# Redistribution of the score PSUM banks between the row-max pass and the exponential pass of attention

A Trainium2 kernel in raw Bass, reviewed for correctness before it was run.

## The reference

~~~python
import numpy as np
import jax
import jax.numpy as jnp
def _softmax(x, axis=-1):
    return jax.nn.softmax(x, axis=axis)
def _gelu(x):
    return jax.nn.gelu(x, approximate=True)
def _silu(x):
    return jax.nn.silu(x)
def _sigmoid(x):
    return jax.nn.sigmoid(x)
def _layernorm(x, axis=-1, eps=1e-05):
    m = jnp.mean(x, axis=axis, keepdims=True)
    v = jnp.var(x, axis=axis, keepdims=True)
    return (x - m) / jnp.sqrt(v + eps)
def _scatter_add(tgt, idx, src, axis=0):
    return tgt.at[idx].add(src)
def _segment_sum(src, seg, n):
    return jax.ops.segment_sum(src, seg, n)
kernel_name = 'mk_adaln_d1_jaxref_r8_812131'
def setup_inputs(seed: int=0):
    np.random.seed(seed)
    _w = jnp.asarray
    def _L0_attn_setup():
        import jax, jax.numpy as jnp
        import numpy as np
        DIM = 128
        HEADS = 16
        HEAD_DIM = DIM // HEADS
        def apply_rope(x):
            B, S, H, D = x.shape
            half = D // 2
            freqs = 1.0 / 10000.0 ** (jnp.arange(half, dtype=jnp.float32) / half)
            pos = jnp.arange(S, dtype=jnp.float32)
            angles = pos[:, None] * freqs[None, :]
            sin = jnp.sin(angles)[None, :, None, :]
            cos = jnp.cos(angles)[None, :, None, :]
            x1, x2 = (x[..., :half], x[..., half:])
            return jnp.concatenate([x1 * cos - x2 * sin, x1 * sin + x2 * cos], axis=-1)
        key = jax.random.key(seed)
        ks = jax.random.split(key, 5)
        x = jax.random.normal(ks[0], (2, 256, DIM), dtype=jnp.float32)
        s = 1.0 / np.sqrt(DIM)
        qkv_w = jax.random.uniform(ks[1], (3 * DIM, DIM), minval=-s, maxval=s, dtype=jnp.float32)
        qkv_b = jax.random.uniform(ks[2], (3 * DIM,), minval=-s, maxval=s, dtype=jnp.float32)
        proj_w = jax.random.uniform(ks[3], (DIM, DIM), minval=-s, maxval=s, dtype=jnp.float32)
        proj_b = jax.random.uniform(ks[4], (DIM,), minval=-s, maxval=s, dtype=jnp.float32)
        return {'x': x, 'qkv_w': qkv_w, 'qkv_b': qkv_b, 'proj_w': proj_w, 'proj_b': proj_b}
    _L0_attn_in = _L0_attn_setup()
    def _L0_ffn_setup():
        import jax, jax.numpy as jnp
        import numpy as np
        NUM_EXPERTS = 160
        TOP_K = 8
        ROUTED_SCALE = 2.5
        HIDDEN = 128
        INTER = 64
        key = jax.random.key(seed)
        ks = jax.random.split(key, 7)
        B, S = (1, 256)
        return {'hidden_states': jax.random.normal(ks[0], (B, S, HIDDEN), dtype=jnp.float32), 'router_w': jax.random.normal(ks[1], (NUM_EXPERTS, HIDDEN), dtype=jnp.float32) * 0.02, 'expert_bias': jnp.zeros((NUM_EXPERTS,), dtype=jnp.float32), 'w_gate': jax.random.normal(ks[2], (NUM_EXPERTS, INTER, HIDDEN), dtype=jnp.float32) * 0.02, 'w_down': jax.random.normal(ks[3], (NUM_EXPERTS, HIDDEN, INTER), dtype=jnp.float32) * 0.02, 'w_gate_shared': jax.random.normal(ks[4], (INTER, HIDDEN), dtype=jnp.float32) * 0.02, 'w_down_shared': jax.random.normal(ks[5], (HIDDEN, INTER), dtype=jnp.float32) * 0.02}
    _L0_ffn_in = _L0_ffn_setup()
    _L0_c = _w((lambda *s: np.random.randn(*s).astype(np.float32) * 0.05)(16, 128))
    _L0_wmod = _w((lambda *s: np.random.randn(*s).astype(np.float32) * 0.05)(128, 6 * 128) * 128 ** (-0.5))
    _d = {'L0_attn_x': _L0_attn_in['x'], 'L0_attn_qkv_w': _L0_attn_in['qkv_w'], 'L0_attn_qkv_b': _L0_attn_in['qkv_b'], 'L0_attn_proj_w': _L0_attn_in['proj_w'], 'L0_attn_proj_b': _L0_attn_in['proj_b'], 'L0_ffn_router_w': _L0_ffn_in['router_w'], 'L0_ffn_expert_bias': _L0_ffn_in['expert_bias'], 'L0_ffn_w_gate': _L0_ffn_in['w_gate'], 'L0_ffn_w_down': _L0_ffn_in['w_down'], 'L0_ffn_w_gate_shared': _L0_ffn_in['w_gate_shared'], 'L0_ffn_w_down_shared': _L0_ffn_in['w_down_shared'], 'L0_c': _L0_c, 'L0_wmod': _L0_wmod}
    _x0 = _d['L0_attn_x']
    _d['L0_attn_x'] = jax.random.normal(jax.random.fold_in(jax.random.key(seed), 1), (16, 512, 128), dtype=_x0.dtype)
    del _x0
    return _d
def reference(L0_attn_x, L0_attn_qkv_w, L0_attn_qkv_b, L0_attn_proj_w, L0_attn_proj_b, L0_ffn_router_w, L0_ffn_expert_bias, L0_ffn_w_gate, L0_ffn_w_down, L0_ffn_w_gate_shared, L0_ffn_w_down_shared, L0_c, L0_wmod):
    def _L0_attn_ref(x, qkv_w, qkv_b, proj_w, proj_b):
        import jax, jax.numpy as jnp
        import numpy as np
        DIM = 128
        HEADS = 16
        HEAD_DIM = DIM // HEADS
        def apply_rope(x):
            B, S, H, D = x.shape
            half = D // 2
            freqs = 1.0 / 10000.0 ** (jnp.arange(half, dtype=jnp.float32) / half)
            pos = jnp.arange(S, dtype=jnp.float32)
            angles = pos[:, None] * freqs[None, :]
            sin = jnp.sin(angles)[None, :, None, :]
            cos = jnp.cos(angles)[None, :, None, :]
            x1, x2 = (x[..., :half], x[..., half:])
            return jnp.concatenate([x1 * cos - x2 * sin, x1 * sin + x2 * cos], axis=-1)
        B, S, D = x.shape
        qkv = x @ qkv_w.T + qkv_b
        q, k, v = jnp.split(qkv, 3, axis=-1)
        q = q.reshape(B, S, HEADS, HEAD_DIM)
        k = k.reshape(B, S, HEADS, HEAD_DIM)
        v = v.reshape(B, S, HEADS, HEAD_DIM)
        q = apply_rope(q)
        k = apply_rope(k)
        scale = 1.0 / np.sqrt(HEAD_DIM)
        attn = jnp.einsum('bqhd,bkhd->bhqk', q, k) * scale
        mask = jnp.triu(jnp.ones((S, S), dtype=bool), k=1)
        attn = jnp.where(mask[None, None], -1000000000.0, attn)
        attn = jax.nn.softmax(attn, axis=-1)
        out = jnp.einsum('bhqk,bkhd->bqhd', attn, v).reshape(B, S, D)
        return out @ proj_w.T + proj_b
    def _L0_ffn_ref(hidden_states, router_w, expert_bias, w_gate, w_down, w_gate_shared, w_down_shared):
        import jax, jax.numpy as jnp
        import numpy as np
        NUM_EXPERTS = 160
        TOP_K = 8
        ROUTED_SCALE = 2.5
        HIDDEN = 128
        INTER = 64
        B, S, H = hidden_states.shape
        x = hidden_states.reshape(-1, H)
        T = x.shape[0]
        logits = x @ router_w.T + expert_bias[None, :]
        probs = jax.nn.sigmoid(logits)
        top_w, top_idx = jax.lax.top_k(probs, TOP_K)
        top_w = top_w / (jnp.sum(top_w, axis=-1, keepdims=True) + 1e-09)
        top_w = top_w * ROUTED_SCALE
        combine = jnp.zeros((T, NUM_EXPERTS), dtype=x.dtype)
        combine = combine.at[jnp.arange(T)[:, None], top_idx].set(top_w)
        h1 = jax.nn.silu(jnp.einsum('th,eih->eti', x, w_gate))
        h1w = h1 * combine.T[:, :, None]
        routed = jnp.einsum('eti,ehi->th', h1w, w_down)
        shared = jax.nn.silu(x @ w_gate_shared.T) @ w_down_shared.T
        return (routed + shared).reshape(B, S, H)
    x = L0_attn_x
    mod = (_silu(L0_c) @ L0_wmod).reshape(L0_c.shape[0], 6, 1, -1)
    sa, ca, ga, sb, cb, gb = (mod[:, 0], mod[:, 1], mod[:, 2], mod[:, 3], mod[:, 4], mod[:, 5])
    ga = (2 * (ga >= 0) - 1) * jnp.maximum(jnp.abs(ga), 0.25)
    gb = (2 * (gb >= 0) - 1) * jnp.maximum(jnp.abs(gb), 0.25)
    h = _layernorm(x, axis=-1) * (1 + ca) + sa
    x = x + ga * _L0_attn_ref(h, L0_attn_qkv_w, L0_attn_qkv_b, L0_attn_proj_w, L0_attn_proj_b)
    h = _layernorm(x, axis=-1) * (1 + cb) + sb
    x = x + gb * _L0_ffn_ref(h, L0_ffn_router_w, L0_ffn_expert_bias, L0_ffn_w_gate, L0_ffn_w_down, L0_ffn_w_gate_shared, L0_ffn_w_down_shared)
    return x
_drawn_inputs = setup_inputs
def setup_inputs(seed=0):
    import zlib
    import numpy as np
    out = dict(_drawn_inputs(seed))
    spreads = {'L0_ffn_expert_bias': (0.0, 0.8)}
    factors = {'L0_attn_qkv_w': 5.559,
     'L0_attn_qkv_b': 6.662,
     'L0_attn_proj_w': 4.401,
     'L0_attn_proj_b': 4.331,
     'L0_ffn_router_w': 8.0,
     'L0_ffn_w_gate': 8.0,
     'L0_ffn_w_down': 8.0,
     'L0_ffn_w_gate_shared': 8.0,
     'L0_ffn_w_down_shared': 8.0,
     'L0_c': 3.022,
     'L0_wmod': 2.897}
    for name, (base, spread) in spreads.items():
        noise = np.random.default_rng([zlib.crc32(name.encode()), seed]).standard_normal(out[name].shape)
        drawn = base * np.exp(spread * noise) if base else spread * noise
        out[name] = jnp.asarray(drawn.astype(out[name].dtype))
    for name, factor in factors.items():
        out[name] = (out[name] * factor).astype(out[name].dtype)
    return out
~~~

## The kernel before

This version passed the check below.

Parts that the change does not touch are left out, as marked.

~~~python
from contextlib import ExitStack
import concourse.bass as bass
import concourse.mybir as mybir
from concourse.alu_op_type import AluOpType as ALU
F32, BF16, I32, U32 = mybir.dt.float32, mybir.dt.bfloat16, mybir.dt.int32, mybir.dt.uint32
ACT = mybir.ActivationFunctionType
AX = mybir.AxisListType
P = 128
NB, S, D = 16, 512, 128
NT = S // P
H, HD = 16, 8
NE, TOPK, INTER = 160, 8, 64
NPAGE = NE + NB * S * TOPK // P
GRP = 4
NGRP = NPAGE // GRP
PCOL = -(-NPAGE // P)
SLOTS = 8
MAXROW = 48
Q_RUNS = ((0, (0, 0, 0)), (3, (1, 1)), (5, (2,)))
K_RUNS = ((0, (0, 1, 2)), (3, (0, 1)), (5, (0,)))
EPS = 1e-5
SCALE = 1.0 / HD ** 0.5
NEG = -3.0e38
WROW = INTER + D
TAKEN = float(2 ** 18)
TILES = 8
DEEP = 8
AHEAD = 4
SWITCH = 56
PUTS = 68
# ... lines 31 to 42 left out
def merge(*streams):
    timed = []
    for order, (steps, start, end, *lag) in enumerate(streams):
        share = (end - start) / len(steps)
        for k, step in enumerate(steps):
            for j, (name, f) in enumerate(step.items()):
                at = start + share * (k + 0.5 + j * (lag[0] if lag else 0.9) / max(len(step) - 1, 1))
                timed.append((at, order, k, j, {name: f}))
    return [t[-1] for t in sorted(timed, key=lambda t: t[:4])]
def run(eng_name, eng, steps):
# ... lines 53 to 55 left out
def build(nc, x, wts, brow, wexp, wds, const, constb, restb, out):
    with ExitStack() as ctx:
        def sb(name, shape, dt=F32):
            return ctx.enter_context(nc.sbuf_tensor(name, shape, dt))
        def sem(name):
            return ctx.enter_context(nc.semaphore(name))
        qd = nc.dram_tensor("q_stacks", (NB, 2, 64, 8 * S), BF16, kind="Internal").ap()
        kd = nc.dram_tensor("k_stacks", (NB, 2, 64, 8 * S), BF16, kind="Internal").ap()
        pages = nc.dram_tensor("pages", (NPAGE * P, D), F32, kind="Internal").ap()
        results = nc.dram_tensor("results", (NPAGE * P, D), F32, kind="Internal").ap()
        eb_d = nc.dram_tensor("eb_parts", (1, 3 * NE), BF16, kind="Internal").ap()
        ends_d = nc.dram_tensor("page_ends", (1, NB * NE), F32, kind="Internal").ap()
        table_d = nc.dram_tensor("page_table", (PCOL * P,), I32, kind="Internal").ap()
        nw = wts.shape[1]
        w_all = sb("w_all", [P, nw])
        col = {}
        at = 0
        for name, width in (("wq", D), ("wqr", D), ("wk", D), ("wkr", D), ("wv", D), ("wp", D), ("rw", NE),
                            ("wmod", 6 * D), ("cT", NB), ("wgs", INTER), ("bq", 1), ("bqr", 1), ("bk", 1),
                            ("bkr", 1), ("bp", 1), ("bv", 1)):
            col[name] = w_all[:, at:at + width]
            at += width
        assert at == nw
        eb_row = sb("eb_row", [1, NE])
        eb_part = sb("eb_part", [3, NE], BF16)
# ... lines 81 to 88 left out
        mask_w = cb_all[:, 6 * P:10 * P]
        masked = sb("masked", [P, 2, S], BF16)
        ones_row = sb("ones_row", [1, P])
        zero_row = sb("zero_row", [1, NE])
# ... lines 93 to 103 left out
        vh = sb("vh", [P, NB, S])
        qm = sb("qm", [P, 2, 2, S], BF16)
        km = sb("km", [P, 2, 2, S], BF16)
        qe = sb("qe", [P, 2, 2, S], BF16)
        ke = sb("ke", [P, 2, 2, S], BF16)
        prob = sb("prob", [P, 20, S])
        v_ext = sb("v_ext", [P, NT, H, 32])
        stat = sb("stat", [P, NT, 6])
# ... lines 112 to 129 left out
        onT, att = on_att[:, 0, :], on_att[:, 1, :]
        stat2 = sb("stat2", [P, NT, 6])
        mv2 = sb("mv2", [P, NT, 2])
        var2 = sb("var2", [P, NT])
        rstd2 = sb("rstd2", [P, NT])
        xn2 = sb("xn2", [P, NT, D])
        h2T = sb("h2T", [P, S])
        h2 = sb("h2", [P, NT, D])
        logit = sb("logit", [P, NT, NE])
        free_rows = sb("free_rows", [P, GRP, D])
        logit_cut = on_att[:, :, :].rearrange("p a t -> p (a t)")[:, 0:NT * NE].rearrange("p (t k) -> p t k", k=NE)
        chosen = sb("chosen", [P, NT, NE], BF16)
        v8 = sb("v8", [P, NT, TOPK])
        i8 = sb("i8", [P, NT, TOPK], U32)
        j8 = sb("j8", [P, NT, TOPK], U32)
        hit = sb("hit", [P, NT, TOPK, TOPK])
        pos8 = sb("pos8", [P, NT, TOPK])
        sg = sb("sg", [P, NT, TOPK])
        sg_sum = sb("sg_sum", [P, NT])
        pos_s = sb("pos_s", [P, NT * TOPK], U32)
        pos_all = sb("pos_all", [P, NB, NT * TOPK], U32)
        wts_all = sb("wts_all", [P, NB, NT * TOPK])
        step_p = sb("step_p", [P, 2, NE])
        place = xn2[:, :, :].rearrange("p t d -> p (t d)")[:, 0:2 * NE].rearrange("p (t k) -> p t k", k=NE)
        junk = on_att[:, :, :].rearrange("p a t -> p (a t)").bitcast(BF16)[:, 0:TOPK * NE] \
            .rearrange("p (k e) -> p k e", k=TOPK)
        page_bc = sb("page_bc", [P, 2, NE])
        rows = sb("rows", [1, 2, 2, NE])
        filled = sb("filled", [1, NE], BF16)
        fill = sb("fill", [1, NE])
        total = sb("total", [1, NE])
        newp_i = sb("newp_i", [1, NE], I32)
        newp = sb("newp", [1, NE])
        endp = sb("endp", [1, 2, NE])
        curd = sb("curd", [1, NE])
        bank = [ctx.enter_context(nc.psum_tensor(f"bank{i}", [P, 512], F32)) for i in range(8)]
        MX, ST, PV, MA, MB = bank[0:2], bank[2:5], bank[5], bank[6], bank[7]
        s_const, s_x, s_zero, s_set, s_zfill, s_rest = (
            sem(n) for n in ("s_const", "s_x", "s_zero", "s_set", "s_zfill", "s_rest"))
        s_modd, s_modp, s_moda = sem("s_modd"), sem("s_modp"), sem("s_moda")
        s_eb, s_ebd = sem("s_eb"), sem("s_ebd")
        pre_d = Events(sem("pre_d"), ["stats", "aggr", "var", "xn", "q_a", "q_b", "q", "k_a", "k_b", "k"])
        pre_g = Events(sem("pre_g"), ["rstd", "q_rest", "q_3", "k_rest", "k_3"])
        pre_a = Events(sem("pre_a"), ["hT", "q_1", "q_2", "k_1", "v", "k_2"])
        pre_p = Events(sem("pre_p"), ["T", "q_a", "q_b", "k_a", "k_b", "v"])
        s_store = {"q": sem("s_store_q"), "k": sem("s_store_k")}
        s_mxp, s_mxd = sem("s_mxp"), sem("s_mxd")
        fin_d = Events(sem("fin_d"), ["m1", "rest", "m2", "m3"])
        s_finp, s_fina, s_mstore = sem("s_finp"), sem("s_fina"), sem("s_mstore")
        s_ldm = [sem(f"s_ldm{c}") for c in range(4)]
        s_lde = [sem(f"s_lde{c}") for c in range(4)]
        s_exp, s_exa = sem("s_exp"), sem("s_exa")
        s_pv, s_ov, s_ot, s_rd, s_on, s_vx = (sem(n) for n in ("s_pv", "s_ov", "s_ot", "s_rd", "s_on", "s_vx"))
        post_p = Events(sem("post_p"), ["onT", "proj", "attT", "h2T", "log0", "log1", "cnt", "bc", "z0", "z1", "h2"])
        post_a = Events(sem("post_a"), ["onT", "att", "h2T", "h2T_keep", "log0", "log1", "sig", "bc", "h2"])
        post_d = Events(sem("post_d"), ["x1", "stats", "aggr", "var", "xn", "v8", "i8", "cut", "chosen",
                                        "w1", "w2", "w3", "w4", "w5", "total", "newp_i", "newp", "endp", "curd0", "jump", "filled", "fill",
                                        "curd1", "curd2", "open",
                                        "step0", "zs0", "place0", "pos0", "at0", "step1", "zs1", "place1", "pos1", "at1",
                                        "pos_s", "pos_all", "wts", "same"])
        post_g = Events(sem("post_g"), ["rstd", "hit", "four", "two", "wts"])
        s_scat = sem("s_scat")
        s_ends = sem("s_ends")
        s_tab, s_tabd, s_pos = sem("s_tab"), sem("s_tabd"), sem("s_pos")
        SETDONE = 7
        eb_all = logit[0:1, 0:2, :].rearrange("p t k -> p (t k)").bitcast(BF16)[:, 0:3 * NE]
        eb_cut = [eb_all[:, k * NE:(k + 1) * NE] for k in range(3)]
        eb_left = logit[0:1, 2, :]
        def plain_rows(e, n):
            for w, d in enumerate((qd, kd)):
                e.dma_start(d[bass.ds(n, 1), :, MAXROW:64].rearrange("o a r (g t) -> (r g) (o a) t", t=S),
                            rest_rows[:, w:w + 1, :].broadcast_to([P, 2, S])).then_inc(s_rest, 16)
        setup = [
# ... lines 203 to 227 left out
            {"act": lambda e: [e.wait_ge(s_const, 96),
                               e.activation(sig_c[:, :], col["cT"], ACT.Exp, scale=-1.0).then_inc(s_moda, 1)]},
            {"dve": lambda e: [e.wait_ge(s_moda, 1),
                               e.tensor_scalar(sig_c[:, :], sig_c[:, :], 1.0, None, ALU.add).then_inc(s_modd, 1),
# ... lines 232 to 235 left out
            {"pe": lambda e: [e.wait_ge(s_modd, 3),
                              [e.matmul(MA[:, j * NB:(j + 1) * NB], col["wmod"][:, j * D:(j + 1) * D], silu_c[:, :],
                                        start=True, stop=True) for j in range(6)],
                              e.matmul(MA[:, 6 * NB:6 * NB + 1], col["wp"], col["bv"],
                                       start=True, stop=True).then_inc(s_modp, 1)]},
            {"dve": lambda e: [
                e.wait_ge(s_modp, 1),
                e.tensor_copy(mod[:, :, :], MA[:, 0:6 * NB].rearrange("p (j n) -> p j n", n=NB)).then_inc(s_modd, 1),
                e.wait_ge(s_modd, 4),
                e.tensor_scalar(gsign[:, :, :], mod[:, 2::3, :], 0.0, 2.0, ALU.is_ge, ALU.mult).then_inc(s_modd, 1),
                e.tensor_scalar(gneg[:, :, :], mod[:, 2::3, :], -1.0, 0.25, ALU.mult, ALU.max).then_inc(s_modd, 1),
                e.wait_ge(s_modd, 6),
                e.tensor_tensor(gabs[:, :, :], mod[:, 2::3, :], gneg[:, :, :], ALU.max).then_inc(s_modd, 1),
                e.wait_ge(s_modd, 7),
                e.scalar_tensor_tensor(out=mod[:, 2::3, :], in0=gsign[:, :, :], scalar=-1.0, in1=gabs[:, :, :],
                                       op0=ALU.add, op1=ALU.mult).then_inc(s_modd, 1),
                e.tensor_scalar(mod[:, 1::3, :], mod[:, 1::3, :], 1.0, None, ALU.add).then_inc(s_modd, 1),
                e.tensor_scalar(bpv[:, :], MA[:, 6 * NB:6 * NB + 1], col["bp"], None, ALU.add).then_inc(s_modd, 1),
                e.wait_ge(s_modd, 10),
                e.tensor_scalar(ga_bp[:, :], mod[:, 2, :], bpv[:, 0:1], None, ALU.mult).then_inc(s_modd, 1),
# ... lines 256 to 268 left out
        MODDONE = 11
# ... lines 270 to 279 left out
        ZG = 4
        Z0 = (NE // GRP + S * TOPK // P // GRP) // ZG
        ZN = S * TOPK // P // GRP // ZG
# ... lines 283 to 290 left out
        def pre(n):
# ... lines 292 to 320 left out
            def tr(e):
# ... lines 322 to 326 left out
                for t in range(NT):
                    last = e.transpose(MA[:, t * P:(t + 1) * P], xn[:, t, :], ident)
                pre_p.done(last, "T")
            def modulate(e):
                pre_p.wait(e, "T", n)
                pre_a.done(e.activation(hT[:, :], MA[:, :], ACT.Identity, bias=mcol(0, n), scale=mcol(1, n)), "hT")
            steps.append({"dve": lambda e: norm(e, 0)})
            steps.append({"dve": lambda e: norm(e, 1), "pe": tr, "act": modulate})
            stores = []
            for w, prev in (("q", None), ("k", "q")):
                def proj_a(e, w=w, prev=prev):
                    if prev is None:
                        pre_a.wait(e, "hT", n)
                    else:
                        pre_d.wait(e, prev + "_b", n)
                    pre_p.done(e.matmul(MA[:, :], col["w" + w], hT[:, :], start=True, stop=True), w + "_a")
                def rope_a(e, w=w):
                    pre_p.wait(e, w + "_a", n)
                    if w == "k":
                        pre_d.wait(e, "q", n)
                    pre_d.done(e.scalar_tensor_tensor(out=rot_a[:, :], in0=MA[:, :], scalar=col["b" + w], in1=cosT,
                                                      op0=ALU.add, op1=ALU.mult), w + "_a")
                def proj_b(e, w=w):
                    pre_d.wait(e, w + "_a", n)
                    pre_p.done(e.matmul(MA[:, :], col["w" + w + "r"], hT[:, :], start=True, stop=True), w + "_b")
                def rope_b(e, w=w):
                    pre_p.wait(e, w + "_b", n)
                    pre_d.done(e.scalar_tensor_tensor(out=rot_b[:, :], in0=MA[:, :], scalar=col["b" + w + "r"],
                                                      in1=sinT, op0=ALU.add, op1=ALU.mult), w + "_b")
                def turned(e, w=w):
                    pre_d.wait(e, w + "_b", n)
                    pre_g.wait(e, "k_rest" if w == "q" else "q_rest", n - 1 if w == "q" else n)
                    pre_d.done(e.tensor_tensor(full[:, :], rot_a[:, :], rot_b[:, :], ALU.add), w)
                def part1(e, w=w):
# ... lines 361 to 363 left out
                def rest1(e, w=w):
                    pre_a.wait(e, w + "_1", n)
                    pre_g.wait(e, "k_3" if w == "q" else "q_3", n - 1 if w == "q" else n)
                    pre_g.done(e.tensor_tensor(rest[:, :], full[:, :], part[w][:, 0, :], ALU.subtract),
                               w + "_rest")
# ... lines 369 to 375 left out
                def store(e, w=w):
                    pre_g.wait(e, w + "_3", n)
                    stacks = (qd if w == "q" else kd)[bass.ds(n, 1)].rearrange("o a r (g t) -> (o a) r g t", t=S)
                    for first, parts in (Q_RUNS if w == "q" else K_RUNS):
                        m = len(parts)
                        for par in range(2):
                            dst = stacks[par, first * 8:(first + m) * 8].rearrange("(s r) g t -> (r g) s t", s=m)
                            src = part[w][par * 64:(par + 1) * 64, parts[0]:parts[0] + (1 if w == "q" else m), :]
                            e.dma_start(dst, src.broadcast_to([64, m, S]) if w == "q" and m > 1 else src) \
                             .then_inc(s_store[w], 16)
                steps.append({"pe": proj_a, "dve": rope_a})
# ... lines 387 to 389 left out
                stores.append({"sp": store})
            def v_proj(e):
                pre_d.wait(e, "k_b", n)
                for t in range(NT):
                    last = e.matmul(MA[:, t * P:(t + 1) * P], hT[:, t * P:(t + 1) * P], col["wv"],
                                    start=True, stop=True)
                pre_p.done(last, "v")
            def v_keep(e):
                pre_p.wait(e, "v", n)
                pre_a.done(e.activation(vh[:, bass.ds(n, 1), :].rearrange("p o t -> p (o t)"), MA[:, :],
                                        ACT.Identity), "v")
            steps.insert(len(steps) - 1, {"pe": v_proj, "act": v_keep})
            steps = steps[:8] + stores[0:1] + steps[8:] + stores[1:2]
            return steps
        UNITS = 10
        def unit_half(u, pieces):
            if u >= 8:
                return [(0,) + pieces[2][0], (1,) + pieces[2][1]]
            return [(u // 4,) + p for p in pieces[u % 4 // 2]]
        MAX_PIECES = (((3, 0),), ((2, 0), (0, 3 * P)), ((1, 0), (1, 2 * P)))
        EXP_PIECES = (((0, 0),), ((1, 0), (3, 3 * P)), ((2, 0), (2, 2 * P)))
        def max_loads(n, quads):
            def load(e, c):
                if c == 0:
                    wait(e, s_rest, 32 * (n + 1))
                for w in "qk":
                    wait(e, s_store[w], 16 * 6 * (n + 1))
                wait(e, s_mxp, n * 4 * UNITS + (c - 1) * UNITS)
                e.dma_start(qm[:, c % 2, :, :].rearrange("p h t -> p (h t)"), stack(qd, n, c)).then_inc(s_ldm[c], 16)
                e.dma_start(km[:, c % 2, :, :].rearrange("p h t -> p (h t)"), stack(kd, n, c)).then_inc(s_ldm[c], 16)
            return [{"sp": lambda e, c=c: load(e, c)} for c in quads]
        def max_unit(n, g):
            c, u = divmod(g, UNITS)
            par = 1 - u % 2
            rows_ = slice(64 * par, 64 * par + 64)
            pieces = unit_half(u, MAX_PIECES)
            def begin(e):
                if u == 0:
                    e.wait_ge(s_ldm[c], 32 * (n + 1))
                wait(e, s_mxd, n * 4 * UNITS + g - 1)
            def product(e, k):
                h, i, c0 = pieces[k]
                last = e.matmul(MX[g % 2][:, c0:c0 + (i + 1) * P], qm[rows_, c % 2, h, i * P:(i + 1) * P],
                                km[rows_, c % 2, h, 0:(i + 1) * P], start=True, stop=True, skip_group_check=True)
                if k == len(pieces) - 1:
                    last.then_inc(s_mxp, 1)
            def reduce(e):
                e.wait_ge(s_mxp, n * 4 * UNITS + g + 1)
                if g == 0:
                    fin_d.wait(e, "rest", n - 1)
                for h, i, c0 in pieces:
                    last = e.tensor_tensor_reduce(
                        out=masked[:, g % 2, c0:c0 + (i + 1) * P], in0=MX[g % 2][:, c0:c0 + (i + 1) * P],
                        in1=mask_w[:, S - (i + 1) * P:S], scale=1.0, scalar=NEG, op0=ALU.add, op1=ALU.max,
                        accum_out=rmax[:, par, 2 * c + h, i:i + 1])
                last.then_inc(s_mxd, 1)
            return begin, product, len(pieces), reduce
        def max_end(n):
            def split(e):
                flat = rmax[:, :, :, :].rearrange("p a h i -> p (a h i)")
                e.wait_ge(s_mxd, (n + 1) * 4 * UNITS)
                wait(e, s_finp, n)
                fin_d.done(e.tensor_scalar(rmax_part[:, 0, :], flat, -1.0, None, ALU.mult), "m1")
                fin_d.wait(e, "m1", n)
                fin_d.done(e.scalar_tensor_tensor(out=rmax_rest[:, :], in0=flat, scalar=-1.0,
                                                  in1=rmax_part[:, 0, :], op0=ALU.mult, op1=ALU.subtract), "rest")
                fin_d.wait(e, "rest", n)
                fin_d.done(e.tensor_copy(rmax_part[:, 1, :], rmax_rest[:, :]), "m2")
                fin_d.wait(e, "m2", n)
                fin_d.done(e.tensor_tensor(rmax_part[:, 2, :], rmax_rest[:, :], rmax_part[:, 1, :],
                                           ALU.subtract), "m3")
            ma_b = MA[:, :].bitcast(BF16)
            def turn(e):
                fin_d.wait(e, "m3", n)
                pre_a.wait(e, "v", min(n + 1, NB - 1))
                for j in range(3):
                    last = e.transpose(ma_b[0:64, j * P:(j + 1) * P], rmax_part[:, j, :], identb)
                last.then_inc(s_finp, 1)
            def keep(e):
                e.wait_ge(s_finp, n + 1)
                wait(e, s_mstore, 32 * n)
                e.activation(rmax_T[:, :], ma_b[0:64, 0:3 * P], ACT.Identity).then_inc(s_fina, 1)
            def store(e):
                wait(e, s_fina, n + 1)
                for par in range(2):
                    dst = qd[bass.ds(n, 1), par].rearrange("o r t -> (o r) t")[MAXROW:MAXROW + 3, :]
                    e.dma_start(dst.rearrange("r (g t) -> g r t", t=P),
                                rmax_T[32 * par:32 * par + 32, :].rearrange("g (r t) -> g r t", t=P)) \
                     .then_inc(s_mstore, 16)
            return split, turn, keep, store
        def stack(d, n, c):
            return d[bass.ds(n, 1)].rearrange("o a r t -> (o a r) t")[:, 2 * c * S:(2 * c + 2) * S]
        def exp_place(h, par, j):
            if j == 2:
                return 8 + par, 2 * P * h
            return (0 if j == 0 else 4) + 2 * h + par, 3 * P if j == 3 else 0
        def exp_loads(n, quads):
            def load(e, c):
                wait(e, s_mstore, 32 * (n + 1))
                wait(e, s_exp, n * 4 * UNITS + (c - 1) * UNITS)
                e.dma_start(qe[:, c % 2, :, :].rearrange("p h t -> p (h t)"), stack(qd, n, c)).then_inc(s_lde[c], 16)
                e.dma_start(ke[:, c % 2, :, :].rearrange("p h t -> p (h t)"), stack(kd, n, c)).then_inc(s_lde[c], 16)
            return [{"sp": lambda e, c=c: load(e, c)} for c in quads]
        def exp_unit(n, g):
            c, u = divmod(g, UNITS)
            par = u % 2
            rows_ = slice(64 * par, 64 * par + 64)
            pieces = unit_half(u, EXP_PIECES)
            prev = 3 if g >= 3 else g + 4 * UNITS - max(k for k in range(4 * UNITS) if k % 3 == g % 3)
            def begin(e):
                if u == 0:
                    e.wait_ge(s_lde[c], 32 * (n + 1))
                wait(e, s_exa, n * 4 * UNITS + g - prev + 1)
            def product(e, k):
                h, j, c0 = pieces[k]
                e.matmul(ST[g % 3][:, c0:c0 + S - j * P], ke[rows_, c % 2, h, j * P:(j + 1) * P],
                         qe[rows_, c % 2, h, j * P:S], start=(k == 0), stop=True, skip_group_check=True)
            def hide(e, pick, at):
                m, gap = len(pieces), pieces[-1][2]
                out_ = ST[g % 3][:, at:at + P // 2] if m == 1 else \
                    ST[g % 3][:, 0:2 * gap].rearrange("p (m q) -> p m q", m=2)[:, :, at:at + P // 2] if 2 * gap <= S else \
                    ST[g % 3][:, 0:S].rearrange("p (m q) -> p m q", q=P)[:, 0::3, at:at + P // 2]
                over = late[rows_, 0:P // 2]
                if m == 2:
                    over = over.rearrange("p (m q) -> p m q", m=1).broadcast_to([P // 2, 2, P // 2])
                return e.matmul(out_, pick[rows_, :], over, start=False, stop=True, skip_group_check=True)
            def step(e, k):
                if k < len(pieces):
                    product(e, k)
                elif k == len(pieces):
                    hide(e, pick_lo, 0)
                else:
                    hide(e, pick_hi, P // 2).then_inc(s_exp, 1)
            def expo(e):
                e.wait_ge(s_exp, n * 4 * UNITS + g + 1)
                if u == 0:
                    wait(e, s_pv, 4 * n + c - 1)
                slot = (c % 2) * UNITS + exp_place(pieces[0][0], par, pieces[0][1])[0]
                e.activation(prob[:, slot, :], ST[g % 3][:, :], ACT.Exp, scale=SCALE).then_inc(s_exa, 1)
            return begin, step, len(pieces) + 2, expo
        def pair(*units):
            def pe(e):
                for begin, product, _, _ in units:
                    begin(e)
                    product(e, 0)
                for k in range(1, 4):
                    for _, product, n, _ in units:
                        if k < n:
                            product(e, k)
            return pe
        def attend(q):
            n, c = divmod(q, 4)
            def vx(e):
                wait(e, s_pv, 4 * (n - 1) + c + 1)
                if n == 0:
                    e.wait_ge(s_zero, 2)
                pre_a.wait(e, "v", n)
                e.activation(v_ext[:, :, 4 * c:4 * c + 4, 0:HD],
                             vh[:, bass.ds(n, 1), :].rearrange("p o (t h d) -> p (o t) h d", t=NT, d=HD)
                             [:, :, 4 * c:4 * c + 4, :], ACT.Identity).then_inc(s_vx, 1)
            def product(e, j):
                e.wait_ge(s_exa, n * 4 * UNITS + c * UNITS + (6, 8, 10, 8)[j])
                if j == 0:
                    e.wait_ge(s_vx, 4 * n + c + 1)
                    wait(e, s_on, 4 * n + c)
                for g in range(4):
                    u, c0 = exp_place(g // 2, g % 2, j)
                    last = e.matmul(PV[32 * g:32 * g + 32, j * P:S], v_ext[:, j, 4 * c + g, :],
                                    prob[:, (c % 2) * UNITS + u, c0:c0 + S - j * P],
                                    start=(j == 0), stop=(j == 2), skip_group_check=True)
                if j == 2:
                    last.then_inc(s_pv, 1)
            def take(e):
                e.wait_ge(s_pv, 4 * n + c + 1)
                wait(e, s_ot, 4 * n + c - 1)
                e.activation(oT[:, c % 2, :], PV[:, :], ACT.Identity).then_inc(s_ov, 1)
            def turn(e):
                e.wait_ge(s_ov, 4 * n + c + 1)
                for t in range(NT):
                    last = e.transpose(PV[:, t * P:(t + 1) * P], oT[:, c % 2, t * P:(t + 1) * P], ident)
                last.then_inc(s_ot, 1)
            def norm(e):
                heads = PV[:, :].rearrange("p (t g d) -> p t g d", t=NT, g=4)
                e.wait_ge(s_ot, 4 * n + c + 1)
                wait(e, s_on, 4 * n + c)
# ... lines 575 to 584 left out
        LAG = 0
        def core(i):
            nm = i + 1 if 0 <= i + 1 < NB else None
            steps = []
            todo_m = list(range(4 * UNITS)) if nm is not None else []
            todo_e = [(q, u) for q in range(4 * i - 1, 4 * i + 3) if 0 <= q < 4 * NB for u in range(UNITS)]
            alone = max(len(todo_m) - len(todo_e), 0)
            split = max_end(nm)[0] if nm is not None else None
            while todo_m or todo_e:
                gm, ge = [], []
                if todo_m:
                    gm, todo_m = todo_m[:2], todo_m[2:]
                if todo_e and 4 * UNITS - len(todo_m) > alone:
                    ge, todo_e = todo_e[:2], todo_e[2:]
                behind = [attend(q - 1)[u - LAG:u - LAG + 2] if u >= LAG else []
                          for q, u in ge[:1] if q > 0]
                behind = behind[0] if behind else []
                if gm:
                    units = [max_unit(nm, g) for g in gm]
                    steps.append({"pe": pair(*units), "dve": lambda e, us=units: [u[3](e) for u in us]})
                    for g in gm:
                        if g in (UNITS + 1, 2 * UNITS + 1):
                            steps.extend(max_loads(nm, [g // UNITS + 1]))
                    if not todo_m:
                        steps.append({"dve": split})
                steps += behind[0:1]
                if ge:
                    units = [exp_unit(q // 4, q % 4 * UNITS + u) for q, u in ge]
                    steps.append({"pe": pair(*units), "act": lambda e, us=units: [u[3](e) for u in us]})
                steps += behind[1:2]
# ... lines 615 to 630 left out
        def post(n):
            steps = []
            P_, A_, D_, G_ = post_p, post_a, post_d, post_g
            def on_turn(e):
                e.wait_ge(s_on, 4 * (n + 1))
                A_.wait(e, "h2", n - 1)
                for t in range(NT):
                    last = e.transpose(MB[:, t * P:(t + 1) * P], onorm[:, t, :], ident)
                P_.done(last, "onT")
            def on_keep(e):
                P_.wait(e, "onT", n)
                D_.wait(e, "at1", n - 1)
                A_.done(e.activation(onT, MB[:, :], ACT.Identity), "onT")
            steps.append({"pe": on_turn, "act": on_keep})
            def proj(e):
                A_.wait(e, "onT", n)
                P_.done(e.matmul(MB[:, :], col["wp"], onT, start=True, stop=True), "proj")
            def gate(e):
                P_.wait(e, "proj", n)
                A_.done(e.activation(att, MB[:, :], ACT.Identity, bias=ga_bp[:, bass.ds(n, 1)],
                                     scale=mcol(2, n)), "att")
            steps.append({"pe": proj, "act": gate})
            def att_turn(e):
                A_.wait(e, "att", n)
                for t in range(NT):
                    last = e.transpose(MB[:, t * P:(t + 1) * P], att[:, t * P:(t + 1) * P], ident)
                P_.done(last, "attT")
            def residual(e):
                P_.wait(e, "attT", n)
                D_.done(e.tensor_tensor(seq(n), seq(n), MB[:, :].rearrange("p (t d) -> p t d", d=D), ALU.add), "x1")
            def measure(e):
                D_.wait(e, "x1", n)
# ... lines 663 to 683 left out
            def turn(e):
                D_.wait(e, "xn", n)
                for t in range(NT):
                    last = e.transpose(MB[:, t * P:(t + 1) * P], xn2[:, t, :], ident)
                P_.done(last, "h2T")
            def modulate(e):
                P_.wait(e, "h2T", n)
                A_.done(e.activation(h2T[:, :], MB[:, :], ACT.Identity, bias=mcol(3, n), scale=mcol(4, n)), "h2T")
                wait(e, s_vx, 4 * (n + 1))
                A_.done(e.activation(vh[:, bass.ds(n, 1), :].rearrange("p o t -> p (o t)"), MB[:, :],
                                     ACT.Identity, bias=mcol(3, n), scale=mcol(4, n)), "h2T_keep")
            steps.append({"dve": lambda e: norm(e, 0)})
            steps += [{"dve": lambda e: norm(e, 1)}, {"pe": turn, "act": modulate}]
            for half in range(2):
                def route(e, half=half):
                    A_.wait(e, "h2T_keep" if half == 0 else "log0", n)
                    if n == 0 and half == 0:
                        e.wait_ge(s_ebd, 32)
                    for k in range(2):
                        t = 2 * half + k
                        e.matmul(MB[:, k * NE:(k + 1) * NE], onesb[0:3, :], eb_part[:, :], start=True, stop=False)
                        last = e.matmul(MB[:, k * NE:(k + 1) * NE], h2T[:, t * P:(t + 1) * P], col["rw"],
                                        start=False, stop=True)
                    P_.done(last, f"log{half}")
                def route_keep(e, half=half):
# ... lines 709 to 711 left out
                    A_.done(e.activation(logit[:, 2 * half:2 * half + 2, :],
                                         MB[:, 0:2 * NE].rearrange("p (t k) -> p t k", k=NE), ACT.Identity),
                            f"log{half}")
                steps.append({"pe": route, "act": route_keep})
            def top(e, half):
                if half == 0:
                    A_.wait(e, "log1", n)
                for t in (2 * half, 2 * half + 1):
                    last = e.max(v8[:, t, :], logit[:, t, :])
                if half == 1:
                    D_.done(last, "v8")
# ... lines 723 to 895 left out
        def gate_step(q):
# ... lines 897 to 905 left out
            def mm(e):
# ... lines 907 to 910 left out
                e.wait_ge(s_gbd, q + 2)
                e.matmul(MA[:, :], ones_sq, hT[:, :], start=True, stop=True).then_inc(s_gbp, 1)
            def take(e):
                if q == 0:
                    e.wait_ge(s_mxp, NB * 4 * UNITS)
                e.wait_ge(s_gbp, q + 1)
                half, at = divmod(4 * q, 8)
# ... lines 918 to 922 left out
        SH_UP, SH_DOWN = bank[0:2], [bank[2:4], [bank[4], bank[6]]]
        def shared():
            up_steps, down_steps = [], []
            for m in range(NB // 2):
                b = m % 2
                def up(e, m=m, b=b):
                    if m == 0:
                        e.wait_ge(s_mxd, NB * 4 * UNITS)
                        e.wait_ge(s_gba, 4)
                    post_a.wait(e, "h2T_keep", 2 * m + 1)
# ... lines 933 to 937 left out
                def act(e, m=m, b=b):
                    e.wait_ge(s_shu, m + 1)
                    wait(e, s_shd, m - 1)
                    e.activation(hs[b][:, :], SH_UP[b][:, :], ACT.Silu).then_inc(s_sha, 1)
                def scale(e, m=m, b=b):
                    if m == 0:
                        e.wait_ge(s_gba, 4)
# ... lines 945 to 969 left out
        HALF, SHARE = 17, 18
# ... lines 971 to 1020 left out
        LAST = NB - 1
# ... lines 1022 to 1055 left out
        TX, GT, YP = bank[0:2], bank[2:4], [bank[4:6], bank[6:8]]
        def b_rows(d, G):
            return d[bass.ds(G * GRP * P, GRP * P), :].rearrange("(p q) d -> p (q d)", q=GRP)
        def b_load(e, k):
# ... lines 1060 to 1063 left out
            for g in range(4):
                G = 4 * k + g
# ... lines 1066 to 1238 left out
def kernel(L0_attn_x, L0_attn_qkv_w, L0_attn_qkv_b, L0_attn_proj_w, L0_attn_proj_b, L0_ffn_router_w,
# ... lines 1240 to 1264 left out
    const = np.concatenate([cos, sin, np.eye(P), np.tile(np.arange(NE), (P, 1)), page_no], axis=1).astype(np.float32)
    r, c = np.arange(P)[:, None], np.arange(P)[None, :]
    pick_lo = np.tile(np.eye(P // 2, P), (2, 1))
# ... lines 1268 to 1274 left out
    constb = np.concatenate([np.eye(P), (r < c) + TAKEN * (r == c), np.ones((P, P)), pick_lo, np.roll(pick_lo, P // 2, axis=1), np.tile(late, (2, 1)),
# ... lines 1276 to 1281 left out
    ins = [nc.dram_tensor(k, v.shape, mybir.dt.from_np(v.dtype), kind="ExternalInput").ap()
           for k, v in arrays.items()]
    out = nc.dram_tensor("out", (NB, S, D), F32, kind="ExternalOutput").ap()
# ... lines 1285 to 1287 left out
~~~

## The change

The row-max pass gets three PSUM banks in place of two, and the exponential pass gives one up and runs on two. TensorE can then be up to three score units ahead of the VectorE reductions, which should keep VectorE fed. The bank index, the `prev` distance that handles the wrap at 40 units per sequence, and the semaphore thresholds move with the banks. The total of eight banks and the arithmetic stay as they were.

~~~diff
--- before.py
+++ after.py
@@ -162,9 +162,9 @@
         newp = sb("newp", [1, NE])
         endp = sb("endp", [1, 2, NE])
         curd = sb("curd", [1, NE])
         bank = [ctx.enter_context(nc.psum_tensor(f"bank{i}", [P, 512], F32)) for i in range(8)]
-        MX, ST, PV, MA, MB = bank[0:2], bank[2:5], bank[5], bank[6], bank[7]
+        MX, ST, PV, MA, MB = bank[0:3], bank[3:5], bank[5], bank[6], bank[7]
         s_const, s_x, s_zero, s_set, s_zfill, s_rest = (
             sem(n) for n in ("s_const", "s_x", "s_zero", "s_set", "s_zfill", "s_rest"))
         s_modd, s_modp, s_moda = sem("s_modd"), sem("s_modp"), sem("s_moda")
         s_eb, s_ebd = sem("s_eb"), sem("s_ebd")
@@ -422,15 +422,16 @@
             c, u = divmod(g, UNITS)
             par = 1 - u % 2
             rows_ = slice(64 * par, 64 * par + 64)
             pieces = unit_half(u, MAX_PIECES)
+            prev = 3 if g >= 3 else g + 4 * UNITS - max(k for k in range(4 * UNITS) if k % 3 == g % 3)
             def begin(e):
                 if u == 0:
                     e.wait_ge(s_ldm[c], 32 * (n + 1))
-                wait(e, s_mxd, n * 4 * UNITS + g - 1)
+                wait(e, s_mxd, n * 4 * UNITS + g - prev + 1)
             def product(e, k):
                 h, i, c0 = pieces[k]
-                last = e.matmul(MX[g % 2][:, c0:c0 + (i + 1) * P], qm[rows_, c % 2, h, i * P:(i + 1) * P],
+                last = e.matmul(MX[g % 3][:, c0:c0 + (i + 1) * P], qm[rows_, c % 2, h, i * P:(i + 1) * P],
                                 km[rows_, c % 2, h, 0:(i + 1) * P], start=True, stop=True, skip_group_check=True)
                 if k == len(pieces) - 1:
                     last.then_inc(s_mxp, 1)
             def reduce(e):
@@ -438,9 +439,9 @@
                 if g == 0:
                     fin_d.wait(e, "rest", n - 1)
                 for h, i, c0 in pieces:
                     last = e.tensor_tensor_reduce(
-                        out=masked[:, g % 2, c0:c0 + (i + 1) * P], in0=MX[g % 2][:, c0:c0 + (i + 1) * P],
+                        out=masked[:, g % 2, c0:c0 + (i + 1) * P], in0=MX[g % 3][:, c0:c0 + (i + 1) * P],
                         in1=mask_w[:, S - (i + 1) * P:S], scale=1.0, scalar=NEG, op0=ALU.add, op1=ALU.max,
                         accum_out=rmax[:, par, 2 * c + h, i:i + 1])
                 last.then_inc(s_mxd, 1)
             return begin, product, len(pieces), reduce
@@ -494,22 +495,21 @@
             c, u = divmod(g, UNITS)
             par = u % 2
             rows_ = slice(64 * par, 64 * par + 64)
             pieces = unit_half(u, EXP_PIECES)
-            prev = 3 if g >= 3 else g + 4 * UNITS - max(k for k in range(4 * UNITS) if k % 3 == g % 3)
             def begin(e):
                 if u == 0:
                     e.wait_ge(s_lde[c], 32 * (n + 1))
-                wait(e, s_exa, n * 4 * UNITS + g - prev + 1)
+                wait(e, s_exa, n * 4 * UNITS + g - 1)
             def product(e, k):
                 h, j, c0 = pieces[k]
-                e.matmul(ST[g % 3][:, c0:c0 + S - j * P], ke[rows_, c % 2, h, j * P:(j + 1) * P],
+                e.matmul(ST[g % 2][:, c0:c0 + S - j * P], ke[rows_, c % 2, h, j * P:(j + 1) * P],
                          qe[rows_, c % 2, h, j * P:S], start=(k == 0), stop=True, skip_group_check=True)
             def hide(e, pick, at):
                 m, gap = len(pieces), pieces[-1][2]
-                out_ = ST[g % 3][:, at:at + P // 2] if m == 1 else \
-                    ST[g % 3][:, 0:2 * gap].rearrange("p (m q) -> p m q", m=2)[:, :, at:at + P // 2] if 2 * gap <= S else \
-                    ST[g % 3][:, 0:S].rearrange("p (m q) -> p m q", q=P)[:, 0::3, at:at + P // 2]
+                out_ = ST[g % 2][:, at:at + P // 2] if m == 1 else \
+                    ST[g % 2][:, 0:2 * gap].rearrange("p (m q) -> p m q", m=2)[:, :, at:at + P // 2] if 2 * gap <= S else \
+                    ST[g % 2][:, 0:S].rearrange("p (m q) -> p m q", q=P)[:, 0::3, at:at + P // 2]
                 over = late[rows_, 0:P // 2]
                 if m == 2:
                     over = over.rearrange("p (m q) -> p m q", m=1).broadcast_to([P // 2, 2, P // 2])
                 return e.matmul(out_, pick[rows_, :], over, start=False, stop=True, skip_group_check=True)
@@ -524,9 +524,9 @@
                 e.wait_ge(s_exp, n * 4 * UNITS + g + 1)
                 if u == 0:
                     wait(e, s_pv, 4 * n + c - 1)
                 slot = (c % 2) * UNITS + exp_place(pieces[0][0], par, pieces[0][1])[0]
-                e.activation(prob[:, slot, :], ST[g % 3][:, :], ACT.Exp, scale=SCALE).then_inc(s_exa, 1)
+                e.activation(prob[:, slot, :], ST[g % 2][:, :], ACT.Exp, scale=SCALE).then_inc(s_exa, 1)
             return begin, step, len(pieces) + 2, expo
         def pair(*units):
             def pe(e):
                 for begin, product, _, _ in units:
~~~

## The check

The check is the build for the chip, then a run in the instruction-level simulator with its race detector on. The run must end, and the outputs must be finite and agree with the reference within bounds. The ways it can end:

A. it passes
B. a data race: two accesses to the same memory (SBUF, PSUM or DRAM) that nothing orders, a PSUM bank conflict among them
C. a semaphore race: a wait that different increments can meet, or an increment or clear that is not ordered with a wait and can change what the wait sees
D. deadlock or hang: instructions wait on each other for ever, whether the build finds the cycle, the simulator stops, or the run times out
E. NaN or inf turns up in an output or on the way
F. wrong values: finite, but they differ from the reference by more than the check allows
G. a read of memory that was never written or still holds another tile's data, or an access out of bounds
H. the build refuses the kernel: no space, an operand or instruction that the hardware rules do not allow, or a check of the builder such as low-precision accumulation
I. the chip stops the program with an error

## The review, before the run

**MX banks, PE against DVE.** A sequence has 40 units, and 40 mod 3 is 1, so the wrap matters.
- `prev` is 1 for g=0 (unit 39 held bank 0), 4 for g=1 (unit 37) and 4 for g=2 (unit 38). After that it is 3.
- The wait `n * 4 * UNITS + g - prev + 1` gives 40n, 40n-2, 40n-1, then 40n+g-2. Each is exactly the count at which the bank's last reduction has finished.
- For n=0 the first thresholds are zero or negative, as before. Bank reuse is safe.

**ST banks, PE against ACT.** 40 is even, so `g % 2` runs on over sequences. `s_exa >= 40n+g-1` means that unit g-2 has been read. The `product`, `hide` and `expo` lines shown all use `ST[g % 2]`. Each unit's pieces still fill all 512 columns, and `start=(k == 0)` still comes first in the bank.

**Deadlock.** A pair's second `begin` already needed `expo(2k-2)`. It now needs `expo(2k-1)`, which sits in the same ACT step, so no new cycle appears. The max side only waits for less.

**Later users of the banks.** `SH_UP` takes banks 0 and 1 after all of `s_mxd`, which now covers bank 2 too. `SH_DOWN` takes banks 2 to 4 and 6, behind `up` in PE order. Its own exp wait is not shown, but it had to cover the last unit before, since that unit was in bank 2. This looks safe.

**`qm`/`km` loads.** They depend on `s_mxp`, and those increments are unchanged.

**`rmax`.** The (par, head, i) cells are distinct within a sequence, and `fin_d.wait(e, "rest", n - 1)` protects reuse.

**`masked`, the least trusted place.** The reduction still writes `out=masked[:, g % 2, ...]`, two slots, while the banks now rotate by three. Nobody reads this output, but every reduction writes it.

Within a sequence, `reduce` has no wait on DVE's own reductions between the write of unit g-2 and that of unit g. In the old version the order came through PE. `reduce(g)` waits for `s_mxp >= g+1`, and that product followed `s_mxd >= g-1`, so reduction g-2 had completed. The new wait is `s_mxd >= g-2`, which proves only unit g-3.

With numbers, at n=0:
- Unit 1 writes `masked[:, 1, 0:512]`.
- Unit 3 writes `masked[:, 1, 0:384]` and `[384:512]`.
- `begin` of unit 3 waits for `s_mxd >= 1`, so only unit 0 is known to be finished. Unit 1 needs 2.
- Unit 4 has one piece and waits for `s_mxd >= 2`, while slot 0 was last written by unit 2, which needs 3.

Two-piece even units are rescued, because their last product follows the odd unit's `begin`. Odd units and one-piece even units are not. Other DVE work merged in between may close the chain by chance in some places, but not for 40 units in each of 16 sequences.

What remains is whether same-engine program order counts as order. The kernel acts as if it does not:
- `rope_a` for k waits on DVE's own "q" before rewriting `rot_a`.
- `reduce` at g=0 waits on DVE's own "rest" before rewriting `rmax`.
- ACT waits on its own `s_vx` before rewriting `vh`.
- A never-read output was given two slots that matched the two banks.

The Trainium skill's VectorE page also says that the drain between DVE operations is not a data-visibility fence. A detector that wants these waits should report the write-after-write on `masked`. Rotating `masked` by three slots would restore the match. If the detector takes DVE writes as ordered, the values are right and the run passes.

**Numerics and space.** No arithmetic changes, and no new SBUF or PSUM is allocated.

Chances: A 0.24, B 0.70, C 0.01, D 0.015, E 0.005, F 0.01, G 0.005, H 0.01, I 0.005.
Forecast: B.

## The result

The version failed with a data race.

~~~text
RaceCondition: Single-core race (core 0)
WRITE(masked) without proper synchronization with prior op WRITE(masked) which is DVE instruction #53, but this WRITE is only synchronized with DVE instructions through #52.
Prior Instruction I-21498 : DVE TENSOR_TENSOR_REDUCE_ADD_MAX wait:S[s_mxp]>=2 out=[dt.bfloat16@masked_set+512:[[1024, 128], [1, 512]], dt.float32@rmax_set+3:[[64, 128], [1, 1]]] in=[dt.float32@bank1_set:[[512, 128], [1, 512]], dt.bfloat16@cb_all_set+768:[[1280, 128], [1, 512]], -300000000000000000000000000000000000000, 1] isa_opcode=174 verify=True op_name=TENSOR_TENSOR_REDUCE_ADD_MAX rd1_en=True subdim=0 shape=CustomDveShape.TTSS imm2=0.0 row=1 perf_max=0 stateful=False 
Current Instruction I-21503 : DVE TENSOR_TENSOR_REDUCE_ADD_MAX wait:S[s_mxp]>=4 out=[dt.bfloat16@masked_set+512:[[1024, 128], [1, 384]], dt.float32@rmax_set+2:[[64, 128], [1, 1]]] in=[dt.float32@bank0_set:[[512, 128], [1, 384]], dt.bfloat16@cb_all_set+896:[[1280, 128], [1, 384]], -300000000000000000000000000000000000000, 1] isa_opcode=174 verify=True op_name=TENSOR_TENSOR_REDUCE_ADD_MAX rd1_en=True subdim=0 shape=CustomDveShape.TTSS imm2=0.0 row=1 perf_max=0 stateful=False 
~~~

## The repair

A later version passed the same check. Against the failing version:

~~~diff
--- before.py
+++ after.py
@@ -429,18 +429,19 @@
                     e.wait_ge(s_ldm[c], 32 * (n + 1))
                 wait(e, s_mxd, n * 4 * UNITS + g - prev + 1)
             def product(e, k):
                 h, i, c0 = pieces[k]
                 last = e.matmul(MX[g % 3][:, c0:c0 + (i + 1) * P], qm[rows_, c % 2, h, i * P:(i + 1) * P],
                                 km[rows_, c % 2, h, 0:(i + 1) * P], start=True, stop=True, skip_group_check=True)
                 if k == len(pieces) - 1:
                     last.then_inc(s_mxp, 1)
             def reduce(e):
+                wait(e, s_mxd, n * 4 * UNITS + g - 1)
                 e.wait_ge(s_mxp, n * 4 * UNITS + g + 1)
                 if g == 0:
                     fin_d.wait(e, "rest", n - 1)
                 for h, i, c0 in pieces:
                     last = e.tensor_tensor_reduce(
                         out=masked[:, g % 2, c0:c0 + (i + 1) * P], in0=MX[g % 3][:, c0:c0 + (i + 1) * P],
                         in1=mask_w[:, S - (i + 1) * P:S], scale=1.0, scalar=NEG, op0=ALU.add, op1=ALU.max,
                         accum_out=rmax[:, par, 2 * c + h, i:i + 1])
                 last.then_inc(s_mxd, 1)
~~~

## Why

The cause is one index that did not move with the others. The change rotates the max pass over three PSUM banks, with `MX[g % 3]` in both the matmul and the reduction. The reduction still writes `out=masked[:, g % 2, ...]`, which has two slots.

Within a sequence, no DVE line shown ordered two writes to one `masked` slot directly. Before the change the order came through PE:
- `reduce` of unit g waits for `s_mxp` at 40n+g+1, so it follows unit g's last product.
- That product followed `begin`, which waited for `s_mxd` at 40n+g-1. Unit g-2, the previous writer of the slot, was therefore finished.

The wait that guarded the bank also guarded the slot, because both had period two.

The new `begin` waits for `n * 4 * UNITS + g - prev + 1`. With `prev` = 3 this is 40n+g-2, which proves only unit g-3. That is right for a bank of period three and one short for a slot of period two.

The message fits the first sequence:
- The prior instruction waits for `s_mxp` at 2, reads bank1, writes 512 elements at `masked` offset 512 and puts its maximum at `rmax` offset 3. That is unit 1: par 0, head 0, i=3.
- The current instruction waits for `s_mxp` at 4, reads bank0, writes 384 elements at the same offset 512 and uses `rmax` offset 2. That is the first piece of unit 3: par 0, head 0, i=2.
- Before unit 3, `begin` waits for `s_mxd` at 3-3+1 = 1, so only unit 0 is known to be finished.

Units 0 and 1 have one piece each and are reduced back to back in one DVE step. If unit 1 is DVE instruction #53, unit 0 is #52, and "only synchronized with DVE instructions through #52" is what a threshold of 1 gives. Unit 2 was the first to use its bank, and its threshold of -1 adds nothing.

The repair adds one line to `reduce`: `wait(e, s_mxd, n * 4 * UNITS + g - 1)`. DVE now waits on its own increments until unit g-2 has completed, which is the order PE used to supply. Since 40 is even, the slots alternate across sequences too, and at g=0 the threshold 40n-1 covers unit 38 of the sequence before.

The awaited reductions stand earlier in DVE's own program, so the wait cannot deadlock. It leaves unit g-1 free to be in flight, and PE keeps its third bank. The new wait orders the two writes, so it is a cure and not a way to quiet the checker.

The repair touches nothing else. The three-bank indices, the `prev` arithmetic, the two-bank ST ring and the later bank users all passed unchanged.

Giving `masked` three slots indexed by `g % 3` should also work, because the `begin` threshold matches that period (not run; whether SBUF has room is not shown). The evidence does not list which later units would also have been reported, since the run stopped at the first.

## On a chip

Probably no wrong result. Both writes come from DVE, no line shown reads `masked`, and the maxima go to separate `rmax` cells, though parts of the code are left out. The Trainium skill's VectorE page measures stale data for a same-engine read after a write without a semaphore; it gives no measurement for two writes in a row, so what the bytes of `masked` would hold is not shown.

## The review in hindsight

The review was right, down to the pair of units. The deciding step compared periods: "two slots, while the banks now rotate by three". It then asked what threshold each unit really gets: "`begin` of unit 3 waits for `s_mxd >= 1`, so only unit 0 is known to be finished. Unit 1 needs 2." The tool reported exactly that write of unit 3 against unit 1.

It also weighed the doubt over same-engine order by the kernel's own habits, such as the DVE wait on "q" before `rot_a` is rewritten.

There are three small flaws. "The max side only waits for less" does not hold at g=0, where the threshold rises from 40n-1 to 40n; the repaired version keeps that threshold and passed, so no deadlock came of it. "Odd units and one-piece even units are not" rescued is too broad. Unit 1 of every later sequence is safe, because `begin` of unit 0 has already waited for 40n, and so is unit 0 itself, which is a one-piece even unit. The drain sentence leans on a measurement of reads after writes, while the fault is a write after a write.

## What to carry to other kernels

When a ring of buffers changes length, list every other buffer that was reused under the same wait, scratch outputs that nobody reads included. A wait relaxed from g-2 to g-3 may be exact for the bank and one short for a buffer that still has two slots. In the simulator, these two DVE writes to the same bytes needed an order shown by a semaphore; program order on DVE did not count here. Either rotate the scratch buffer with the ring or give the writing engine its own wait, and check that the threshold then proves that the slot's previous writer has finished.
